# A change to a kernel

A Trainium2 kernel in raw Bass. Each change is traced through the code before it is run; then its result is given, and at the end why.

## The inputs

The reference program's inputs, by name, type and shape:

~~~text
x: float32 [4, 512, 128]
ctx_1024: float32 [4, 154, 128]
mask_Bx1xSxS2_if1: int32 [4, 1, 512, 154]
L0_xattn_w_sim: float32 [384]
L0_xattn_b_sim: float32 [1]
L0_xattn_W_qv: float32 [512, 128]
L0_xattn_b_qv: float32 [128]
L0_ffn_Wg: float32 [128, 8]
L0_ffn_bg: float32 [8]
L0_ffn_W0: float32 [8, 128, 512]
L0_ffn_b0: float32 [8, 512]
L0_ffn_W1: float32 [8, 128, 512]
L0_ffn_b1: float32 [8, 512]
L0_ffn_W2: float32 [8, 512, 128]
L0_ffn_b2: float32 [8, 128]
L1_xattn_Wv: float32 [8, 8]
L1_xattn_Wk: float32 [8, 8]
L1_xattn_Wq: float32 [8, 8]
L1_xattn_Wo: float32 [128, 128]
L1_xattn_bo: float32 [128]
L1_ffn_wg: float32 [128, 8]
L1_ffn_W1: float32 [8, 128, 512]
L1_ffn_b1: float32 [8, 512]
L1_ffn_W2: float32 [8, 512, 128]
L1_ffn_b2: float32 [8, 128]
L2_xattn_ln_gamma: float32 [128]
L2_xattn_ln_beta: float32 [128]
L2_xattn_w_q: float32 [128, 1024]
L2_xattn_w_kv: float32 [128, 2048]
L2_xattn_w_out: float32 [1024, 128]
L2_xattn_b_out: float32 [128]
L2_xattn_gate: float32 [1]
L2_ffn_wg: float32 [128, 8]
L2_ffn_w1: float32 [8, 128, 256]
L2_ffn_w2: float32 [8, 256, 128]
L3_xattn_w_q: float32 [128, 1024]
L3_xattn_w_k: float32 [128, 1024]
L3_xattn_w_v: float32 [128, 1024]
L3_xattn_w_o: float32 [1024, 128]
L3_ffn_W_router: float32 [128, 8]
L3_ffn_b_router: float32 [8]
L3_ffn_W1: float32 [8, 128, 512]
L3_ffn_b1: float32 [8, 512]
L3_ffn_W2: float32 [8, 512, 128]
L3_ffn_b2: float32 [8, 128]
~~~

## The kernel

This version passes the check below. Parts that the changes do not touch are left out, as marked.

~~~python
import concourse.bass as bass
from concourse import mybir
from contextlib import ExitStack
def xattn_moe_stack(nc, t, out):
    F32, F32R, BF16 = mybir.dt.float32, mybir.dt.float32r, mybir.dt.bfloat16
    U32, I32 = mybir.dt.uint32, mybir.dt.int32
    ALU, ACT, AX = mybir.AluOpType, mybir.ActivationFunctionType, mybir.AxisListType
    B, S, D = t["x"].shape
    SK = t["ctx_1024"].shape[1]
    P = 128
    TB = S // P
    NT = B * TB
    KC = 2
    CK = SK // KC
    E = t["L0_ffn_Wg"].shape[1]
    HEADS = 16
# ... lines 17 to 21 left out
    FFN = [
        dict(w1="L0_ffn_W1", w0="L0_ffn_W0", w2="L0_ffn_W2", wg="L0_ffn_Wg", bg="L0_ffn_bg", b2="L0_ffn_b2", act=ACT.Silu),
        dict(w1="L1_ffn_W1", w0=None, w2="L1_ffn_W2", wg="L1_ffn_wg", bg=None, b2="L1_ffn_b2", act=ACT.Gelu),
        dict(w1="L2_ffn_w1", w0=None, w2="L2_ffn_w2", wg="L2_ffn_wg", bg=None, b2=None, act=ACT.Gelu),
        dict(w1="L3_ffn_W1", w0=None, w2="L3_ffn_W2", wg="L3_ffn_W_router", bg="L3_ffn_b_router", b2="L3_ffn_b2", act=ACT.Relu),
# ... lines 27 to 43 stand in the diff
    def one(i):
        return slice(i, i + 1) if isinstance(i, int) else bass.ds(i, 1)
    with ExitStack() as ctx:
        def sb(name, shape, dt=F32):
            return ctx.enter_context(nc.sbuf_tensor(name, shape, dt))
        def sem(name):
            return ctx.enter_context(nc.semaphore(name))
        x_tok = sb("x_tok", [P, NT, D])
        xn_tok = sb("xn_tok", [P, NT, D])
        xnT = sb("xnT", [P, B * S])
        acc = sb("acc", [P, B * S])
# ... lines 55 to 60 left out
        ones = sb("ones", [P, P])
        tri = sb("tri", [P, P])
        iota8 = sb("iota8", [P, E])
# ... lines 64 to 69 stand in the diff
        ctxT = sb("ctxT", [P, B * SK])
        mask_f = sb("mask_f", [P, SK])
        mask_bf = sb("mask_bf", [P, NT, SK], BF16)
        maskT = sb("maskT", [CK, KC, B * S], BF16)
# ... lines 74 to 100 left out
        mask_room = mask_bf[:, :, :].rearrange("p n s -> p (n s)").bitcast(F32)
        hqT, xhq = mask_room[:, 0:S], mask_room[:, S:2 * S]
# ... lines 103 to 121 stand in the diff
        bg = sb("bg", [P, 2, E])
        b2 = sb("b2", [E, 3, D])
# ... lines 124 to 136 left out
        cTf = xn_tok[0:E, :, :].rearrange("p n d -> p (n d)")
        cT = sb("cT", [LO + E, B * S], F32R)
# ... lines 139 to 149 stand in the diff
        ps = ctx.enter_context(nc.psum_tensor("ps", [P, 8, 512], F32))
        in_x = sem("in_x")
        in_ctx = sem("in_ctx")
        in_vec = sem("in_vec")
        in_mask = sem("in_mask")
        in_ffn = sem("in_ffn")
        in_l1 = sem("in_l1")
        zeroed = sem("zeroed")
        const_g = sem("const_g")
        const_v = sem("const_v")
        vec = sem("vec")
        ctxT_ps = sem("ctxT_ps"); ctxT_ok = sem("ctxT_ok")
        bias_ps = sem("bias_ps"); bias_ok = sem("bias_ok")
        mb_ok = sem("mb_ok"); mt_ps = sem("mt_ps"); mt_ok = sem("mt_ok")
        gate_ok = sem("gate_ok")
        ln_var = sem("ln_var"); ln_rstd = sem("ln_rstd"); ln_ok = sem("ln_ok")
        xT_ps = sem("xT_ps"); xT_ok = sem("xT_ok")
        x_new = sem("x_new"); accT_ps = sem("accT_ps")
        z_pre = sem("z_pre"); z_cps = sem("z_cps"); z_c = sem("z_c")
        z_sc = sem("z_sc"); z_mx = sem("z_mx"); z_mT = sem("z_mT"); z_nm = sem("z_nm"); z_bm = sem("z_bm")
# ... lines 170 to 178 stand in the diff
        f_lg = sem("f_lg"); f_d = sem("f_d"); f_e = sem("f_e"); f_oh = sem("f_oh"); f_rank = sem("f_rank")
        f_comb = sem("f_comb"); f_cps = sem("f_cps"); f_cf = sem("f_cf"); f_c = sem("f_c")
        f_ips = sem("f_ips"); f_init = sem("f_init")
# ... lines 182 to 188 stand in the diff
            return slice(b * S, (b + 1) * S)
        def tiles(b):
            return slice(b * TB, (b + 1) * TB)
# ... lines 192 to 196 left out
        def _(sp):
            for b in range(B):
                sp.dma_start(x_tok[:, tiles(b), :], x_d[b]).then_inc(in_x, 16)
            sp.dma_start(w_sim[:, :], t["L0_xattn_w_sim"].rearrange("(a p) -> p a", a=3), allow_slow_non_contiguous=True).then_inc(in_vec, 16)
            sp.dma_start(b_sim[:, :], t["L0_xattn_b_sim"].rearrange("(p a) -> p a", a=1).broadcast_to([P, 1])).then_inc(in_vec, 16)
# ... lines 202 to 206 left out
            sp.dma_start(gate[:, :], t["L2_xattn_gate"].rearrange("(p a) -> p a", a=1).broadcast_to([P, 1])).then_inc(in_vec, 16)
# ... lines 208 to 217 left out
            dh, rows = ATT[1]["dh"], ATT[1]["rows"]
# ... lines 219 to 222 left out
            for j in range(4):
                for g in range(4):
                    h = 4 * g + j
                    sp.dma_start(woP[rows * j:rows * j + dh, g, :],
                                 t["L1_xattn_Wo"][:, dh * h:dh * h + dh].rearrange("e d -> d e"), allow_slow_non_contiguous=True).then_inc(in_l1, 16)
            def load_expert(f, u, e):
                n = f["nc"]
                for name, dst in (("w1", w1_s[u]), ("w0", w0_s[u])):
                    if f[name]:
                        sp.dma_start(dst[:, 0:n * P].rearrange("p (a f) -> p a f", a=1),
                                     t[f[name]].rearrange("e p f -> p e f")[:, one(e), :]).then_inc(f_w[u], 16)
                sp.dma_start(w2_s[u][:, 0:n, :].rearrange("p (a c) d -> p a c d", a=1),
                             t[f["w2"]].rearrange("e (c p) d -> p e c d", p=P)[:, one(e), :, :]).then_inc(f_w[u], 16)
            for l, f in enumerate(FFN[:NL_FFN]):
                wait(sp, f_y, KB[l])
                load_expert(f, 0, 0)
                load_expert(f, 1, 1)
                with sp.Fori(0, E // 2 - 1) as i:
                    for u in range(2):
                        sp.wait_ge(f_y, i * (2 * B) + (KB[l] + B * (u + 1)))
                        load_expert(f, u, i * 2 + (2 + u))
            for b in range(B):
# ... lines 245 to 250 stand in the diff
                pool.memset(wP[n][:, :], 0.0)
            pool.memset(woP[:, :, :], 0.0).then_inc(zeroed, 1)
            pool.dma_start(ctx_tok[:, :, :], t["ctx_1024"].rearrange("b (c p) d -> p (b c) d", p=CK)).then_inc(in_ctx, 16)
# ... lines 254 to 263 left out
            pool.affine_select(out=tri[:, :], in_=tri[:, :], compare_op=ALU.is_ge, fill=0.0, base=0,
                               pattern=[[1, P]], channel_multiplier=-1)
            pool.affine_select(out=selh_src[:, :, :], in_=selh_src[:, :, :], compare_op=ALU.not_equal, fill=1.0, base=0,
                               pattern=[[-1, 4], [0, CK]], channel_multiplier=1)
            pool.affine_select(out=sel_src[:, :, :], in_=sel_src[:, :, :], compare_op=ALU.not_equal, fill=1.0, base=0,
                               pattern=[[-1, E], [0, P]], channel_multiplier=1).then_inc(const_g, 1)
# ... lines 270 to 286 stand in the diff
                    src = [t["L2_xattn_w_q"].rearrange("p (g c) -> p g c", c=P), kv[0], kv[1],
                           t["L2_xattn_w_out"].rearrange("(g p) e -> p g e", p=P)]
                else:
# ... lines 290 to 299 stand in the diff
            for s in range(N_SUB):
                l = s // 2
# ... lines 302 to 309 left out
                if s % 2 == 0 and l:
                    with pool.Fori(1, ATT[l]["ng"]) as g:
# ... lines 312 to 317 stand in the diff
                act.wait_ge(ctxT_ps, m + 1)
                copy_(ctxT[:, m * 2 * SK:(m + 1) * 2 * SK], ps[:, m, 0:2 * SK], ctxT_ok)
            act.wait_ge(bias_ps, 1)
            copy_(biasT[:, :], ps[:, 2, 0:P], bias_ok)
# ... lines 322 to 328 left out
            def xT(s):
                for b in range(B):
                    act.wait_ge(xT_ps, B * s + b + 1)
                    if s == 4:
                        act.activation(xnT[:, bsl(b)], ps[:, b, :], ACT.Identity, bias=beta[:, 0:1], scale=gamma[:, 0:1]).then_inc(xT_ok, 1)
                    else:
                        copy_(xnT[:, bsl(b)], ps[:, b, :], xT_ok)
            def attention0():
                act.wait_ge(z_cps, 1)
                copy_(cj[:, :], ps[0:CK, 4, 0:B * KC], z_c, bias=b_sim[0:CK, 0:1])
                for b in range(B):
                    act.wait_ge(z_mT, b + 1)
                    act.activation(nm0[:, bsl(b)], ps[0:1, 6, :], ACT.Copy, scale=-1.0).then_inc(z_nm, 1)
                    act.wait_ge(z_bps, b + 1)
                    act.activation(nbmax[:, b:b + 1], ps[:, 7, 0:1], ACT.Copy, scale=-1.0).then_inc(z_nb, 1)
                    act.wait_ge(z_nb, b + 1)
                    act.activation(eb[:, tiles(b)], mx0b[:, tiles(b)], ACT.Exp, bias=nbmax[:, b:b + 1]).then_inc(z_eb, 1)
                act.wait_ge(z_c, 1)
                for b in range(B):
# ... lines 348 to 350 left out
                    for c in range(KC):
                        n = b * KC + c
                        act.activation(prob[b % 2][:, c, :], ps[0:CK, 2 * (b % 2) + c, :], ACT.Exp, bias=cj[:, n:n + 1]).then_inc(z_p, 1)
# ... lines 354 to 356 left out
            def y_out(b):
                act.wait_ge(z_y, b + 1)
# ... lines 359 to 385 stand in the diff
                act.wait_ge(f_d, l + 1)
                if l == 1:
                    act.activation(dexp[:, :, :], dexp[:, :, :], ACT.Exp).then_inc(f_e, 1)
                else:
                    act.activation(r_e[:, :], r_d[:, :], ACT.Exp).then_inc(f_e, 1)
# ... lines 391 to 398 left out
                with act.Fori(0, E // 2) as i:
                    for k in range(2 * B):
                        u, K = k // B, KB[l] + k
                        act.wait_ge(f_wps, i * (2 * B) + (K + 1))
                        wait(act, f_yd, i * (2 * B) + (K if k == 0 else K - 1))
                        copy_(wrep[:, k % 2, :], ps[:, 6 + k % 2, :], f_wr)
                        for c in range(n):
                            A = AB[l] + n * k + c
                            act.wait_ge(f_h, i * (2 * B * n) + (A + 1))
                            if f["w0"]:
                                wait(act, f_hd, i * (2 * B * n) + (A - c if k == 0 and c < 2 else A - 1))
                                dst, src = gS[:, c % 2, :], ps[:, c % 2, :]
                            else:
                                dst, src = hT[k % 2][:, c, :], ps[:, c, :]
                            if l == 2:
                                act.activation(dst, src, f["act"]).then_inc(f_a, 1)
                            else:
                                act.activation(dst, src, f["act"], bias=b1_slot[u][:, c:c + 1]).then_inc(f_a, 1)
            for s in range(N_SUB):
# ... lines 418 to 422 left out
                elif s == 0:
                    attention0()
                else:
# ... lines 426 to 431 stand in the diff
                ins.then_inc(vec, 1)
                dve.wait_ge(vec, step[0])
            dve.wait_ge(const_g, 7)
# ... lines 435 to 453 stand in the diff
                    link(dve.tensor_tensor(xn_tok[:, tb, :], src[:, tb, :], mean, ALU.add))
                    link(dve.tensor_tensor(ln_sq[:, :, :], xn_tok[:, tb, :], xn_tok[:, tb, :], ALU.mult))
                    link(dve.tensor_reduce(ln_v[:, tb], ln_sq[:, :, :], AX.X, ALU.add))
                    dve.tensor_scalar(ln_v[:, tb], ln_v[:, tb], 1.0 / D, EPS, ALU.mult, ALU.add).then_inc(ln_var, 1)
# ... lines 458 to 461 left out
                    dve.tensor_tensor(xn_tok[:, tb, :], xn_tok[:, tb, :], r, ALU.mult).then_inc(ln_ok, 1)
                    dve.wait_ge(ln_ok, B * j + b + 1)
            def finish(s):
                for b in range(B):
                    dve.wait_ge(accT_ps, B * s + b + 1)
                    dve.tensor_tensor(x_tok[:, tiles(b), :], x_tok[:, tiles(b), :],
                                      ps[:, 6 + b % 2, :].rearrange("p (n d) -> p n d", n=TB), ALU.add).then_inc(x_new, 1)
                    dve.wait_ge(x_new, B * s + b + 1)
            def mask_bias():
                dve.wait_ge(in_mask, 16)
                for n in range(NT):
                    link(dve.tensor_scalar(mask_f[:, :], mask_i[:, n, :], 0.0, None, ALU.not_equal))
                    link(dve.tensor_reduce(row_any[:, n:n + 1], mask_f[:, :], AX.X, ALU.max))
# ... lines 475 to 480 stand in the diff
                for b in range(B):
                    dve.wait_ge(z_sc, b + 1)
                    link(dve.tensor_reduce(mx0[:, tiles(b)], ps[:, 0:TB, 0:SK], AX.X, ALU.max))
                    dve.tensor_scalar(mx0b[:, tiles(b)], mx0[:, tiles(b)], b_sim[:, 0:1], None, ALU.add).then_inc(z_mx, 1)
                    dve.wait_ge(z_nm, b + 1)
                    dve.tensor_reduce(bmax[:, b:b + 1], ps[0:1, 6, :], AX.X, ALU.max).then_inc(z_bm, 1)
                    dve.wait_ge(z_hps, b + 1)
                    link(dve.reciprocal(hc_r[:, b:b + 1], ps[:, 7, 2:3]))
                    dve.tensor_tensor(hc[:, b:b + 1], ps[:, 7, 4:5], hc_r[:, b:b + 1], ALU.mult).then_inc(z_hc, 1)
                dve.wait_ge(z_hc, B)
                for b in range(B):
                    dve.wait_ge(z_o, b + 1)
                    wait(dve, z_y, b)
                    link(dve.reciprocal(rsum[:, :], ps[:, 5, :]))
                    link(dve.tensor_tensor(hqT, ps[:, 4, :], rsum[:, :], ALU.mult))
                    dve.tensor_tensor(xhq, hqT, xnT[:, bsl(b)], ALU.mult)
# ... lines 497 to 540 stand in the diff
                f = FFN[l]
                dve.wait_ge(f_lg, l + 1)
# ... lines 543 to 548 left out
                for n in range(NT):
                    ins = dve.max(m8[:, n, :], lg[:, n, :])
                link(ins)
                for n in range(NT):
                    ins = dve.max_index(ix8[:, n, :], m8[:, n, :], lg[:, n, :])
# ... lines 554 to 591 left out
            def ffn(l):
# ... lines 593 to 599 left out
                with dve.Fori(0, E // 2) as i:
# ... lines 601 to 608 left out
                    def y_acc(k):
                        K = KB[l] + k
                        dve.wait_ge(f_y, i * (2 * B) + (K + 1))
                        dve.wait_ge(f_wr, i * (2 * B) + (K + 1))
                        dve.tensor_tensor(yw[:, :], ps[:, 4 + k % 2, :], wrep[:, k % 2, :], ALU.mult).then_inc(f_ym, 1)
                        dve.wait_ge(f_ym, i * (2 * B) + (K + 1))
                        dve.tensor_tensor(acc[:, bsl(k % B)], acc[:, bsl(k % B)], yw[:, :], ALU.add).then_inc(f_yd, 1)
                        dve.wait_ge(f_yd, i * (2 * B) + (K + 1))
                    for k in range(2 * B):
                        if f["w0"]:
                            for c in range(n):
                                A = AB[l] + n * k + c
                                dve.wait_ge(f_a, i * (2 * B * n) + (A + 1))
                                bias = b0_slot[k // B][:, c:c + 1]
                                dve.scalar_tensor_tensor(out=hT[k % 2][:, c, :], in0=ps[:, 2 + c % 2, :], scalar=bias,
                                                         in1=gS[:, c % 2, :], op0=ALU.add, op1=ALU.mult).then_inc(f_hd, 1)
                        if k:
                            y_acc(k - 1)
                    y_acc(2 * B - 1)
            j = 0
# ... lines 629 to 634 stand in the diff
                    layer_norm(j, xn_tok)
                    j += 1
                if s % 2:
                    ffn(s // 2)
                elif s == 0:
                    attention0()
                else:
                    attention(s // 2)
# ... lines 643 to 648 stand in the diff
            for m in range(2):
                for n in range(4):
                    last = pe.transpose(ps[:, m, n * CK:(n + 1) * CK], ctx_tok[:, 4 * m + n, :], ident[0:CK, 0:CK])
# ... lines 652 to 674 left out
            def finish(s, sem_, base):
                for b in range(B):
                    pe.wait_ge(sem_, base + (b + 1 if s % 2 else B))
                    if b >= 2:
                        pe.wait_ge(x_new, B * s + b - 1)
                    for k in range(TB):
                        last = pe.transpose(ps[:, 6 + b % 2, k * P:(k + 1) * P], acc[:, b * S + k * P:b * S + (k + 1) * P], ident[:, :])
                    last.then_inc(accT_ps, 1)
            def attention0():
# ... lines 684 to 688 left out
                for b in range(B):
                    keys = slice(b * SK, (b + 1) * SK)
# ... lines 691 to 713 left out
                def scores(b):
                    if b >= 2:
                        pe.wait_ge(z_p, KC * (b - 1))
                    for c in range(KC):
                        n = b * KC + c
                        bank = ps[0:CK, 2 * (b % 2) + c, :]
                        mm(bank, keys0[:, n * CK:(n + 1) * CK], xnT[:, bsl(b)], start=True, stop=False)
                        last = mm(bank, selh[0:1, 0, :], nm0[:, bsl(b)], start=False, stop=True)
                    last.then_inc(z_s, 1)
                scores(0)
                for b in range(B):
                    if b + 1 < B:
                        scores(b + 1)
                    pe.wait_ge(z_p, KC * (b + 1))
                    wait(pe, z_f, b)
# ... lines 729 to 734 left out
                    wait(pe, z_acc, b)
                    for k, feat in enumerate((xnT[:, bsl(b)], hqT, xhq, xhc[:, :])):
                        last = mm(ps[:, 7, :], w_qv[:, k, :], feat, start=(k == 0), stop=(k == 3))
# ... lines 738 to 824 stand in the diff
                n = f["nc"]
                pe.wait_ge(xT_ok, B * (2 * l + 2))
                for k in range(NT):
                    last = mm(ps[:, 5, k * E:(k + 1) * E], xnT[:, k * P:(k + 1) * P], wg[:, l, :], start=True, stop=True)
                last.then_inc(f_lg, 1)
                if l == 1:
# ... lines 831 to 833 left out
                    mm(ps[:, 6, 0:NT * E], ones[:, :], cum[0][:, :, :], start=False, stop=True).then_inc(f_rank, 1)
# ... lines 835 to 850 left out
                with pe.Fori(0, E // 2) as i:
# ... lines 852 to 871 left out
                    def down(k):
                        u, K = k // B, KB[l] + k
                        wait(pe, f_yd, i * (2 * B) + (K if k == 0 else K - 1))
                        for c in range(n):
                            A = AB[l] + n * k + c
                            pe.wait_ge(f_hd if f["w0"] else f_a, i * (2 * B * n) + (A + 1))
                            last = mm(ps[:, 4 + k % 2, :], w2_s[u][:, c, :], hT[k % 2][:, c, :], start=(c == 0), stop=(c == n - 1))
                        last.then_inc(f_y, 1)
# ... lines 880 to 884 left out
            for s in range(N_SUB):
                l = s // 2
                xT(s)
                if s % 2:
                    ffn(l)
# ... lines 890 to 902 stand in the diff
def kernel(**inputs):
    import numpy as _np
# ... lines 905 to 908 left out
    for name, value in inputs.items():
# ... lines 910 to 917 left out
~~~

## The check

Each version is built for the chip and then run in the instruction-level simulator with its race detector on. The run must end, and the outputs must be finite and agree with the reference within bounds. A version can fail by a data race, a semaphore race, a deadlock, NaN or inf, wrong values, a read of memory that it has not written, or a refusal by the build. The simulator fills memory that was never written with NaN and refuses most reads of bytes that still belong to an earlier tile. The race detector takes semaphore waits and drains, with what follows from them, as order. Queue order serves between TensorE's matmuls and transposes, except in the row-tile case below; on another engine it does not order a compute instruction's write after an earlier compute instruction's read, whatever the distance. It also counts as data races, when nothing orders them, two engines on one PSUM bank and 32-partition quadrant, reads included; two matmuls from different row tiles of one tiling mode into one bank and quadrant; and two Pool instructions in which different Q7 cores both read or both write the same 16 partitions, the cores being counted from each operand's start partition. A wait on an engine's compute instruction covers its earlier compute instructions. Most reads of SBUF or PSUM bytes last written under another tensor's name are refused, padding included.

## Change 1, to the kernel above

~~~diff
--- before.py
+++ after.py
@@ -27,17 +27,30 @@
     ]
     for f in FFN:
         f["nc"] = t[f["w1"]].shape[2] // P
-    KB = [l * E * B for l in range(5)]
-    AB = [sum(f["nc"] for f in FFN[:l]) * E * B for l in range(5)]
+    KB = [1 + l * E * B for l in range(5)]
+    AB = [1 + sum(f["nc"] for f in FFN[:l]) * E * B for l in range(5)]
     WB = [sum(3 if f["w0"] else 2 for f in FFN[:l]) * 16 * (E // 2) for l in range(5)]
     ATT = [None, dict(hg=4, dh=8, scale=D ** -0.5), dict(hg=2, dh=64, scale=64 ** -0.5), dict(hg=2, dh=64, scale=64 ** -0.5)]
     for a in ATT[1:]:
         a["ng"] = HEADS // a["hg"]
         a["rows"] = P // a["hg"]
         a["nh"] = a["hg"] // 2
-    GB = [0, 0, 4, 12, 20]
-    UB = [0, 0] + [B * HEADS * l for l in (1, 2, 3)]
-    MB = [0, 0, 4 * 16, 4 * 16 + 8 * 8, 4 * 16 + 16 * 8]
+        a["nj"] = 1 if a["hg"] == 4 else 2
+        a["jobs"] = [("q", j, b) for b in range(B) for j in range(a["nj"])] + \
+                    [("k", j, m) for m in range(2) for j in range(a["nj"])] + [("v", 0, 0), ("v", 0, 1)]
+    def before(count):
+        out_, n = [0, 1], 1
+        for a in ATT[1:]:
+            n += count(a) * a["ng"]
+            out_.append(n)
+        return out_
+    GB = before(lambda a: 1)
+    OB = before(lambda a: B)
+    UB = before(lambda a: B * a["hg"])
+    MB = before(lambda a: B * TB * a["nh"])
+    JB = before(lambda a: len(a["jobs"]))
+    AW = [0, 0] + [16 * n for n in (4 * 3, 4 * 3 + 8 * 5)]
+    HB = before(lambda a: len(a["jobs"]) - 2)
     def wait(eng, sem, value):
         if not isinstance(value, int) or value > 0:
             eng.wait_ge(sem, value)
@@ -64,6 +77,8 @@
         ident_bf = sb("ident_bf", [P, P], BF16)
         sel_all = sb("sel_all", [LO + E, E, P], F32R)
         sel_slot = [sb(f"sel_slot{u}", [LO + E, P], F32R) for u in range(2)]
+        rep_i = sb("rep_i", [P, 3], I32)
+        neg_lo = sb("neg_lo", [P, 3])
         selh_src = sb("selh_src", [4, 4, CK])
         selh = sb("selh", [4, 4, CK], F32R)
         ctx_tok = sb("ctx_tok", [CK, B * KC, D])
@@ -103,19 +118,23 @@
         xhc = sb("xhc", [P, S])
         wP = [sb(f"wP{n}", [P, 4 * P]) for n in range(3)]
         woP = sb("woP", [P, 4, P])
-        wq_s = sb("wq_s", [P, P])
-        wk_s = sb("wk_s", [P, P])
+        wq_s = sb("wq_s", [P, 2, 2, 64])
+        wk_s = sb("wk_s", [P, 2, 2, 64])
         wv_s = sb("wv_s", [P, P])
         wo_s = sb("wo_s", [P, P])
-        q_r = sb("q_r", [P, B * S], F32R)
-        kz = {4: sb("kz4", [P, 4, B * SK]), 2: sb("kz2", [P, 2, B * SK])}
-        kz_r = {4: sb("kz4_r", [P, 4, B * SK], F32R), 2: sb("kz2_r", [P, 2, B * SK], F32R)}
+        q_s = sb("q_s", [P, 2, B * S], F32R)
+        q_h = sb("q_h", [P, 2, S], F32R)
+        kz_h = sb("kz_h", [P, 2 * SK], F32R)
+        kz = sb("kz", [P, 4, B * SK], F32R)
+        k_hi = sb("k_hi", [P, 2, B * SK], F32R)
+        k_lo = sb("k_lo", [P, 2, B * SK], F32R)
         v_room = sb("v_room", [P, B * KC, P])
         v = v_room[0:CK, :, :]
         mx = sb("mx", [P, B, TB, 4])
         nm = sb("nm", [4, B * S], F32R)
-        prob_room = [sb(f"prob{n}", [P, KC, S]) for n in range(2)]
-        prob = [r[0:CK, :, :] for r in prob_room]
+        h_room = sb("h_room", [P, 2 * 4 * S])
+        p_room = sb("p_room", [P, 4 * KC * S])
+        prob = [r[0:CK, n * KC * S:(n + 1) * KC * S].rearrange("p (c s) -> p c s", c=KC) for r in (p_room, h_room) for n in range(4)]
         rsum = sb("rsum", [P, S])
         oT = sb("oT", [P, S])
         wg = sb("wg", [P, 4, E])
@@ -139,11 +158,9 @@
         w1_s = [sb(f"w1_s{u}", [P, 4 * P]) for u in range(2)]
         w0_s = [v_room[:, 4 * u:4 * u + 4, :].rearrange("p c f -> p (c f)") for u in range(2)]
         w2_s = [sb(f"w2_s{u}", [P, 4, D]) for u in range(2)]
-        h_room = sb("h_room", [P, 2 * 4 * S])
         hT = [h_room[:, n * 4 * S:(n + 1) * 4 * S].rearrange("p (c s) -> p c s", c=4) for n in range(2)]
-        q = h_room[:, 0:B * S]
         mask_i = h_room[:, 0:NT * SK].bitcast(I32).rearrange("p (n s) -> p n s", n=NT)
-        gS = prob_room[0]
+        gS = p_room[:, 0:2 * S].rearrange("p (c s) -> p c s", c=2)
         wrep = sb("wrep", [P, 2, S])
         sel_src = wrep[0:LO + E, :, :].rearrange("p a s -> p (a s)").rearrange("p (e c) -> p e c", e=E)
         yw = rsum
@@ -170,9 +187,7 @@
         z_bps = sem("z_bps"); z_nb = sem("z_nb"); z_eb = sem("z_eb"); z_hps = sem("z_hps"); z_hc = sem("z_hc")
         z_s = sem("z_s"); z_p = sem("z_p"); z_o = sem("z_o"); z_f = sem("z_f"); z_y = sem("z_y"); z_acc = sem("z_acc")
         a_w = sem("a_w"); a_wo = sem("a_wo")
-        a_qps = sem("a_qps"); a_q = sem("a_q"); a_qr = sem("a_qr")
-        a_kps = sem("a_kps"); a_k = sem("a_k"); a_kr = sem("a_kr")
-        a_vps = sem("a_vps"); a_v = sem("a_v")
+        a_pj = sem("a_pj"); a_hi = sem("a_hi"); a_pd = sem("a_pd")
         a_mps = sem("a_mps"); a_m = sem("a_m"); a_nps = sem("a_nps"); a_n = sem("a_n")
         a_s = sem("a_s"); a_p = sem("a_p"); a_pv = sem("a_pv"); a_o = sem("a_o")
         a_y = sem("a_y"); a_acc = sem("a_acc"); a_zero = sem("a_zero"); a_fin = sem("a_fin")
@@ -182,7 +197,7 @@
         f_w = [sem("f_w0"), sem("f_w1")]
         f_sel = sem("f_sel"); f_wps = sem("f_wps"); f_wr = sem("f_wr")
         f_h = sem("f_h"); f_a = sem("f_a"); f_hd = sem("f_hd"); f_y = sem("f_y"); f_yd = sem("f_yd")
-        a_rs = sem("a_rs"); f_init2 = sem("f_init2"); f_ym = sem("f_ym")
+        a_rs = sem("a_rs"); l1_rep = sem("l1_rep"); f_init2 = sem("f_init2"); f_ym = sem("f_ym")
         out_sem = sem("out_sem")
         block = ctx.enter_context(nc.Block())
         def bsl(b):
@@ -245,6 +260,9 @@
                 sp.wait_ge(x_new, B * (N_SUB - 1) + b + 1)
                 sp.dma_start(out_d[b], x_tok[:, tiles(b), :]).then_inc(out_sem, 16)
             sp.wait_ge(out_sem, 16 * B)
+        def start_at_one(eng, sems):
+            for s_ in sems:
+                eng.sem_inc(s_, 1)
         @block.gpsimd
         def _(pool):
             for n in range(3):
@@ -270,17 +288,18 @@
             pool.wait_ge(const_g, 5)
             pool.affine_select(out=sel_src[:, :, :], in_=sel_src[:, :, :], compare_op=ALU.not_equal, fill=1.0, base=-LO,
                                pattern=[[-1, E], [0, P]], channel_multiplier=1).then_inc(const_g, 1)
-            for hg in (4, 2):
-                pool.memset(kz[hg][:, :, :], 0.0)
+            for n in range(3):
+                pool.iota(rep_i[:, n:n + 1], [[1, 1]], base=0, channel_multiplier=1)
             pool.memset(acc[:, :], 0.0).then_inc(const_g, 1)
             def rstd(j):
                 for b in range(B):
                     pool.wait_ge(ln_var, B * j + b + 1)
                     pool.tensor_tensor(ln_r[:, tiles(b)], ln_v[:, tiles(b)], mhalf[:, tiles(b)], ALU.pow).then_inc(ln_rstd, 1)
             def group_weights(l):
-                a, G = ATT[l], GB[l]
+                a = ATT[l]
                 if l == 1:
                     pool.wait_ge(in_l1, 16 * (3 * HEADS + 16))
+                    pool.wait_ge(l1_rep, 1)
                     src = [w[:, :].rearrange("p (g c) -> p g c", g=4) for w in wP] + [woP[:, :, :]]
                 elif l == 2:
                     kv = t["L2_xattn_w_kv"].rearrange("p (m g c) -> m p g c", m=2, c=P)
@@ -290,10 +309,16 @@
                     src = [t[f"L3_xattn_w_{m}"].rearrange("p (g c) -> p g c", c=P) for m in "qkv"] + \
                           [t["L3_xattn_w_o"].rearrange("(g p) e -> p g e", p=P)]
                 def load(g):
-                    wait(pool, a_vps, g * 2 + 2 * G)
-                    for dst, s in zip((wq_s, wk_s, wv_s), src):
-                        pool.dma_start(dst[:, :].rearrange("p (a c) -> p a c", a=1), s[:, one(g), :]).then_inc(a_w, 16)
-                    wait(pool, a_y, g * B + B * G)
+                    pool.wait_ge(a_pj, g * len(a["jobs"]) + JB[l])
+                    for n, dst in enumerate((wq_s, wk_s)):
+                        if l == 1:
+                            pool.dma_start(dst[:, :, :, :].rearrange("p (a j) r c -> p a (j r c)", a=1)[:, :, 0:P], src[n][:, one(g), :]).then_inc(a_w, 16)
+                        else:
+                            for r in range(2):
+                                pool.dma_start(dst[:, :, r, :].rearrange("p (a j) c -> p a j c", a=1),
+                                               src[n][:, one(g), :].rearrange("p a (j c) -> p a j c", j=2)).then_inc(a_w, 16)
+                    pool.dma_start(wv_s[:, :].rearrange("p (a c) -> p a c", a=1), src[2][:, one(g), :]).then_inc(a_w, 16)
+                    pool.wait_ge(a_y, g * B + OB[l])
                     pool.dma_start(wo_s[:, :].rearrange("p (a c) -> p a c", a=1), src[3][:, one(g), :]).then_inc(a_wo, 16)
                 return load
             j = 0
@@ -312,6 +337,7 @@
                         load(g)
         @block.scalar
         def _(act):
+            start_at_one(act, (f_wr, f_a, a_hi, a_n, a_p))
             def copy_(out_, in_, sem_, **kw):
                 return act.activation(out_, in_, ACT.Identity, **kw).then_inc(sem_, 1)
             for m in range(2):
@@ -359,27 +385,32 @@
                 copy_(acc[:, bsl(b)], ps[:, 7, :], z_acc, bias=b_qv[:, 0:1])
             def attention(l):
                 a = ATT[l]
-                hg, rows, NU = a["hg"], a["rows"], B * a["hg"]
+                hg, NU, jobs = a["hg"], B * a["hg"], a["jobs"]
                 with act.Fori(0, a["ng"]) as g:
+                    for n, (kind, j, b) in enumerate(jobs[:-2]):
+                        act.wait_ge(a_pj, g * len(jobs) + (JB[l] + n + 1))
+                        if kind == "q":
+                            if n >= 2:
+                                act.wait_ge(a_pd, g * len(jobs) + (JB[l] + n - 1))
+                            dst, src = q_h[:, n % 2, :], ps[:, n % 4, :]
+                        else:
+                            if l == 1:
+                                act.wait_ge(a_pd, g * len(jobs) + (JB[l] + n))
+                            dst = kz_h[:, :] if l == 1 else k_hi[:, j, b * 2 * SK:(b + 1) * 2 * SK]
+                            src = ps[:, n % 4, 0:2 * SK]
+                        act.activation(dst, src, ACT.Identity).then_inc(a_hi, 1)
+                    def maxima(b):
+                        act.wait_ge(a_nps, g * B + (OB[l] + b + 1))
+                        act.activation(nm[0:hg, bsl(b)], ps[0:hg, 6, :], ACT.Copy, scale=-1.0).then_inc(a_n, 1)
+                    maxima(0)
                     for b in range(B):
-                        act.wait_ge(a_qps, g * B + (B * GB[l] + b + 1))
-                        copy_(q[:, bsl(b)], ps[:, b, :], a_q)
-                    for m in range(2):
-                        act.wait_ge(a_kps, g * 2 + (2 * GB[l] + m + 1))
+                        act.wait_ge(a_pv, g * B + (OB[l] + max(b - 1, 0)))
                         for j in range(hg):
-                            r = slice(rows * j, rows * j + rows)
-                            last = act.activation(kz[hg][r, j, m * 2 * SK:(m + 1) * 2 * SK], ps[r, 4 + m, 0:2 * SK], ACT.Identity)
-                        last.then_inc(a_k, 1)
-                    for m in range(2):
-                        act.wait_ge(a_vps, g * 2 + (2 * GB[l] + m + 1))
-                        copy_(v[:, 4 * m:4 * m + 4, :], ps[0:CK, 6 + m, :].rearrange("p (n c) -> p n c", n=4), a_v)
-                    for b in range(B):
-                        act.wait_ge(a_nps, g * B + (B * GB[l] + b + 1))
-                        act.activation(nm[0:hg, bsl(b)], ps[0:hg, 6, :], ACT.Copy, scale=-1.0).then_inc(a_n, 1)
-                    for u in range(NU):
-                        act.wait_ge(a_s, g * NU + (UB[l] + u + 1))
-                        wait(act, a_pv, g * NU + (UB[l] + max(u - 1, 0)))
-                        act.activation(prob[u % 2][:, :, :], ps[0:CK, 2 * (u % 2):2 * (u % 2) + 2, :], ACT.Exp, scale=a["scale"]).then_inc(a_p, 1)
+                            u = b * hg + j
+                            if j == hg - 1 and b + 1 < B:
+                                maxima(b + 1)
+                            act.wait_ge(a_s, g * NU + (UB[l] + u + 1))
+                            act.activation(prob[(b % 2) * hg + j][:, :, :], ps[0:CK, 2 * (u % 2):2 * (u % 2) + 2, :], ACT.Exp, scale=a["scale"]).then_inc(a_p, 1)
             def ffn(l):
                 f = FFN[l]
                 n = f["nc"]
@@ -426,6 +457,7 @@
                     attention(s // 2)
         @block.vector
         def _(dve):
+            start_at_one(dve, (f_yd, f_ym, f_hd, a_pd, a_m, a_o, a_rs, a_acc))
             step = [0]
             def link(ins):
                 step[0] += 1
@@ -435,19 +467,20 @@
             dve.tensor_copy(sel_all[:, :, :], sel_src[:, :, :])
             dve.tensor_copy(selh[:, :, :], selh_src[:, :, :])
             dve.tensor_copy(ident_bf[:, :], ident[:, :])
-            for hg in (4, 2):
-                dve.tensor_copy(kz_r[hg][:, :, :], kz[hg][:, :, :])
+            for j in range(4):
+                dve.tensor_copy(kz[:, j, :], acc[:, 0:B * SK])
+            for n, bit in enumerate((3, 4, 6)):
+                link(dve.tensor_scalar(rep_i[:, n:n + 1], rep_i[:, n:n + 1], bit, 1, ALU.logical_shift_right, ALU.bitwise_and))
+            link(dve.tensor_copy(neg_lo[:, :], rep_i[:, :]))
+            link(dve.tensor_scalar(neg_lo[:, :], neg_lo[:, :], -1.0, None, ALU.mult))
             link(dve.tensor_copy(cT[:, :], acc[0:LO + E, :]))
             dve.wait_ge(in_vec, 16 * 9)
             link(dve.tensor_scalar(w2rep[:, :], ones[:, :], w_sim[:, 1:2], None, ALU.mult))
             dve.sem_inc(const_v, 1)
-            for b in range(B):
-                dve.wait_ge(in_x, 16 * B)
+            dve.wait_ge(in_x, 16 * B)
             def layer_norm(j, src, scaled=False):
                 for b in range(B):
                     tb = tiles(b)
-                    if b == 0 and j == 0:
-                        pass
                     link(dve.tensor_reduce(ln_s[:, tb], src[:, tb, :], AX.X, ALU.add))
                     link(dve.tensor_scalar(ln_s[:, tb], ln_s[:, tb], -1.0 / D, None, ALU.mult))
                     mean = ln_s[:, tb].rearrange("p (n a) -> p n a", a=1).broadcast_to([P, TB, D])
@@ -475,6 +508,13 @@
                     link(dve.tensor_scalar(row_neg[:, n:n + 1], row_any[:, n:n + 1], -NEG, None, ALU.mult))
                     dve.tensor_scalar(mask_bf[:, n, :], mask_f[:, :], 1.0, row_neg[:, n:n + 1], ALU.subtract, ALU.mult).then_inc(mb_ok, 1)
                     dve.wait_ge(mb_ok, n + 1)
+            def replicate_columns():
+                dve.wait_ge(in_l1, 16 * (3 * HEADS + 16))
+                for w in wP[0:2]:
+                    cols = w[:, :].rearrange("p (h r o) -> p h r o", r=4, o=8)
+                    for r in range(1, 4):
+                        ins = dve.tensor_copy(cols[:, :, r, :], cols[:, :, 0, :])
+                ins.then_inc(l1_rep, 1)
             def attention0():
                 dve.wait_ge(ctxT_ok, 2)
                 dve.tensor_scalar(keys0[:, :], ctxT[:, :], w_sim[:, 2:3], w_sim[:, 0:1], ALU.mult, ALU.add).then_inc(z_pre, 1)
@@ -497,44 +537,64 @@
                     dve.tensor_scalar(xhc[:, :], xnT[:, bsl(b)], hc[:, b:b + 1], None, ALU.mult).then_inc(z_f, 1)
             def attention(l):
                 a = ATT[l]
-                hg, NU, NM = a["hg"], B * a["hg"], B * a["nh"] * 2
+                hg, nh, rows, jobs = a["hg"], a["nh"], a["rows"], a["jobs"]
+                NM = B * TB * nh
                 dve.memset(acc[:, :], 0.0).then_inc(a_zero, 1)
                 dve.wait_ge(a_zero, l)
                 with dve.Fori(0, a["ng"]) as g:
+                    for n, (kind, j, b) in enumerate(jobs):
+                        h = n if n < len(jobs) - 2 else None
+                        if kind == "v":
+                            dve.wait_ge(a_pj, g * len(jobs) + (JB[l] + n + 1))
+                            dve.tensor_copy(v[:, 4 * b:4 * b + 4, :], ps[0:CK, n % 4, :].rearrange("p (n c) -> p n c", n=4)).then_inc(a_pd, 1)
+                            continue
+                        dve.wait_ge(a_hi, g * (len(jobs) - 2) + (HB[l] + n + 1))
+                        ks = slice(b * 2 * SK, (b + 1) * 2 * SK)
+                        if kind == "q":
+                            m = 0 if l == 1 else 2
+                            ins = dve.scalar_tensor_tensor(out=q_s[:, j, bsl(b)], in0=q_h[:, n % 2, :].bitcast(F32), scalar=neg_lo[:, m:m + 1],
+                                                           in1=ps[:, n % 4, :], op0=ALU.mult, op1=ALU.add)
+                        elif l == 1:
+                            for i in range(hg):
+                                r = slice(rows * i, rows * i + rows)
+                                ins = dve.scalar_tensor_tensor(out=kz[r, i, ks], in0=kz_h[r, :].bitcast(F32), scalar=neg_lo[r, 1:2],
+                                                               in1=ps[r, n % 4, 0:2 * SK], op0=ALU.mult, op1=ALU.add)
+                        else:
+                            ins = dve.tensor_tensor(k_lo[:, j, ks], ps[:, n % 4, 0:2 * SK], k_hi[:, j, ks].bitcast(F32), ALU.subtract)
+                        ins.then_inc(a_pd, 1)
+                    def maxima(b):
+                        for n in range(TB * nh):
+                            dve.wait_ge(a_mps, g * NM + (MB[l] + b * TB * nh + n + 1))
+                            k, h = n // nh, n % nh
+                            dve.tensor_reduce(mx[:, b, k, 2 * h:2 * h + 2], ps[:, 6, 0:2 * SK].rearrange("p (h s) -> p h s", h=2),
+                                              AX.X, ALU.max).then_inc(a_m, 1)
+                    def normalise(b):
+                        dve.wait_ge(a_pv, g * B + (OB[l] + b + 1))
+                        dve.reciprocal(rsum[:, :], ps[:, 5, :]).then_inc(a_rs, 1)
+                        dve.wait_ge(a_rs, g * B + (OB[l] + b + 1))
+                        dve.tensor_tensor(oT[:, :], ps[:, 4, :], rsum[:, :], ALU.mult).then_inc(a_o, 1)
+                    def add_up(b):
+                        dve.wait_ge(a_y, g * B + (OB[l] + b + 1))
+                        dve.wait_ge(a_acc, g * B + (OB[l] + b))
+                        dve.tensor_tensor(acc[:, bsl(b)], acc[:, bsl(b)], ps[:, 7, :], ALU.add).then_inc(a_acc, 1)
+                    maxima(0)
                     for b in range(B):
-                        dve.wait_ge(a_q, g * B + (B * GB[l] + b + 1))
-                        dve.tensor_copy(q_r[:, bsl(b)], q[:, bsl(b)]).then_inc(a_qr, 1)
-                    for m in range(2):
-                        dve.wait_ge(a_k, g * 2 + (2 * GB[l] + m + 1))
-                        dve.tensor_copy(kz_r[hg][:, :, m * 2 * SK:(m + 1) * 2 * SK], kz[hg][:, :, m * 2 * SK:(m + 1) * 2 * SK]).then_inc(a_kr, 1)
-                    n = 0
-                    for b in range(B):
-                        for h in range(a["nh"]):
-                            for w in range(2):
-                                dve.wait_ge(a_mps, g * NM + (MB[l] + n + 1))
-                                bk = 2 * (n % 2)
-                                dve.tensor_reduce(mx[:, b, 2 * w:2 * w + 2, 2 * h:2 * h + 2],
-                                                  ps[:, bk:bk + 2, 0:2 * SK].rearrange("p k (h s) -> p k h s", h=2),
-                                                  AX.X, ALU.max).then_inc(a_m, 1)
-                                n += 1
-                    for b in range(B):
-                        dve.wait_ge(a_pv, g * NU + (UB[l] + hg * (b + 1)))
-                        link_o(dve.reciprocal(rsum[:, :], ps[:, 5, :]), g * B + (B * GB[l] + b + 1))
-                        dve.tensor_tensor(oT[:, :], ps[:, 4, :], rsum[:, :], ALU.mult).then_inc(a_o, 1)
-                        dve.wait_ge(a_y, g * B + (B * GB[l] + b + 1))
-                        if_prev = g * B + (B * GB[l] + b)
-                        wait(dve, a_acc, if_prev)
-                        dve.tensor_tensor(acc[:, bsl(b)], acc[:, bsl(b)], ps[:, 7, :], ALU.add).then_inc(a_acc, 1)
-                dve.wait_ge(a_acc, B * (GB[l] + a["ng"]))
+                        if b + 1 < B:
+                            maxima(b + 1)
+                        if b >= 2:
+                            add_up(b - 2)
+                        if b >= 1:
+                            normalise(b - 1)
+                    add_up(B - 2)
+                    normalise(B - 1)
+                    add_up(B - 1)
+                dve.wait_ge(a_acc, OB[l + 1])
                 for b in range(B):
                     if l == 1:
                         dve.tensor_scalar(acc[:, bsl(b)], acc[:, bsl(b)], bo1[:, 0:1], None, ALU.add).then_inc(a_fin, 1)
                     elif l == 2:
                         dve.wait_ge(gate_ok, 1)
                         dve.tensor_scalar(acc[:, bsl(b)], acc[:, bsl(b)], bo2[:, 0:1], tgate[:, 0:1], ALU.add, ALU.mult).then_inc(a_fin, 1)
-            def link_o(ins, value):
-                ins.then_inc(a_rs, 1)
-                dve.wait_ge(a_rs, value)
             def wide(ap):
                 return ap.rearrange("p (n a) -> p n a", a=1).broadcast_to([P, NT, E])
             def routing(l):
@@ -629,6 +689,7 @@
             for s in range(N_SUB):
                 if s == 1:
                     mask_bias()
+                    replicate_columns()
                 layer_norm(j, x_tok, scaled=(s == 2))
                 j += 1
                 if s == 4:
@@ -643,6 +704,7 @@
                 finish(s)
         @block.tensor
         def _(pe):
+            start_at_one(pe, (f_wps, f_h, f_y, a_pj, a_mps, a_nps, a_s, a_pv, a_y))
             mm = pe.matmul
             pe.wait_ge(const_g, 7)
             pe.wait_ge(in_ctx, 16)
@@ -738,87 +800,103 @@
                     last.then_inc(z_y, 1)
             def attention(l):
                 a = ATT[l]
-                hg, rows, nh = a["hg"], a["rows"], a["nh"]
-                NU, NM, G = B * hg, B * nh * 2, GB[l]
+                hg, rows, nh, jobs = a["hg"], a["rows"], a["nh"], a["jobs"]
+                NU, NM, NJ = B * hg, B * TB * nh, len(jobs)
                 pe.wait_ge(xT_ok, B * (2 * l + 1))
                 if l == 1:
                     pe.wait_ge(mt_ok, B * KC)
+                nw = 3 if l == 1 else 5
                 with pe.Fori(0, a["ng"]) as g:
-                    pe.wait_ge(a_w, g * 48 + 48 * (G + 1))
-                    wait(pe, a_p, g * NU + UB[l])
-                    for b in range(B):
-                        mm(ps[:, b, :], wq_s[:, :], xnT[:, bsl(b)], start=True, stop=True).then_inc(a_qps, 1)
-                    wait(pe, a_o, g * B + B * G)
-                    for m in range(2):
-                        mm(ps[:, 4 + m, 0:2 * SK], wk_s[:, :], ctxT[:, m * 2 * SK:(m + 1) * 2 * SK], start=True, stop=True).then_inc(a_kps, 1)
-                    wait(pe, a_acc, g * B + B * G)
-                    wait(pe, a_n, g * B + B * G)
-                    for m in range(2):
-                        for n in range(4):
-                            last = mm(ps[0:CK, 6 + m, n * P:(n + 1) * P], ctxT[:, (4 * m + n) * CK:(4 * m + n + 1) * CK], wv_s[:, :], start=True, stop=True)
-                        last.then_inc(a_vps, 1)
-                    pe.wait_ge(a_qr, g * B + (B * G + B))
-                    pe.wait_ge(a_kr, g * 2 + (2 * G + 2))
-                    n = 0
-                    for b in range(B):
-                        for h in range(nh):
-                            for w in range(2):
-                                if n >= 2:
-                                    pe.wait_ge(a_m, g * NM + (MB[l] + n - 1))
-                                for k in range(2):
-                                    tile = b * TB + 2 * w + k
-                                    bank = ps[:, 2 * (n % 2) + k, 0:2 * SK]
-                                    last = mm(bank.rearrange("p (h s) -> p h s", h=2), q_r[:, tile * P:(tile + 1) * P],
-                                              kz_r[hg][:, 2 * h:2 * h + 2, b * SK:(b + 1) * SK], start=True, stop=(l != 1))
-                                    if l == 1:
-                                        last = mm(bank.rearrange("p (h s) -> p h s", h=2), ident_bf[:, :],
-                                                  mask_bf[:, tile:tile + 1, :].broadcast_to([P, 2, SK]), start=False, stop=True)
-                                last.then_inc(a_mps, 1)
-                                n += 1
-                    pe.wait_ge(a_m, g * NM + (MB[l] + NM))
-                    pe.wait_ge(a_v, g * 2 + (2 * G + 2))
-                    for b in range(B):
-                        if b:
-                            pe.wait_ge(a_n, g * B + (B * G + b))
+                    pe.wait_ge(a_w, g * (16 * nw) + (AW[l] + 16 * nw))
+                    pe.wait_ge(a_p, g * NU + UB[l])
+                    for n, (kind, j, b) in enumerate(jobs):
+                        if n >= 4:
+                            pe.wait_ge(a_pd, g * NJ + (JB[l] + n - 3))
+                        wq, wk = (w[:, :, :, :].rearrange("p j r c -> p j (r c)")[:, j, :] for w in (wq_s, wk_s))
+                        if kind == "q":
+                            last = mm(ps[:, n % 4, :], wq, xnT[:, bsl(b)], start=True, stop=True)
+                        elif kind == "k":
+                            last = mm(ps[:, n % 4, 0:2 * SK], wk, ctxT[:, b * 2 * SK:(b + 1) * 2 * SK], start=True, stop=True)
+                        else:
+                            for i in range(4):
+                                last = mm(ps[0:CK, n % 4, i * P:(i + 1) * P], ctxT[:, (4 * b + i) * CK:(4 * b + i + 1) * CK], wv_s[:, :], start=True, stop=True)
+                        last.then_inc(a_pj, 1)
+                    def for_maxima(b, n):
+                        M = b * TB * nh + n
+                        k, h = n // nh, n % nh
+                        tile = b * TB + k
+                        if n == 0 and b:
+                            pe.wait_ge(a_n, g * B + (OB[l] + b))
+                        if M:
+                            pe.wait_ge(a_m, g * NM + (MB[l] + M))
+                        keys = slice(b * SK, (b + 1) * SK)
+                        if l == 1:
+                            bank = ps[:, 6, 0:2 * SK].rearrange("p (h s) -> p h s", h=2)
+                            mm(bank, q_s[:, 0, tile * P:(tile + 1) * P], kz[:, 2 * h:2 * h + 2, keys], start=True, stop=False)
+                            last = mm(bank, ident_bf[:, :], mask_bf[:, tile:tile + 1, :].broadcast_to([P, 2, SK]), start=False, stop=True)
+                        else:
+                            for j in range(2):
+                                last = mm(ps[:, 6, j * SK:(j + 1) * SK], q_s[:, j, tile * P:(tile + 1) * P], k_hi[:, j, keys], start=True, stop=True)
+                        last.then_inc(a_mps, 1)
+                    def maxima_rows(b):
+                        pe.wait_ge(a_m, g * NM + (MB[l] + (b + 1) * TB * nh))
                         for k in range(TB):
                             last = pe.transpose(ps[0:hg, 6, k * P:(k + 1) * P], mx[:, b, k, 0:hg], ident[:, :])
                         last.then_inc(a_nps, 1)
-                    def scores(u):
-                        b, j = u // hg, u % hg
+                    def scores(b, j):
+                        u = b * hg + j
                         if u >= 2:
                             pe.wait_ge(a_p, g * NU + (UB[l] + u - 1))
-                        pe.wait_ge(a_n, g * B + (B * G + b + 1))
+                        if j == 0:
+                            pe.wait_ge(a_n, g * B + (OB[l] + b + 1))
                         for c in range(KC):
                             n = b * KC + c
+                            ks = slice(n * CK, (n + 1) * CK)
                             bank = ps[0:CK, 2 * (u % 2) + c, :]
-                            mm(bank, kz[hg][:, j, n * CK:(n + 1) * CK], q[:, bsl(b)], start=True, stop=False)
                             if l == 1:
+                                mm(bank, kz[:, j, ks], q_s[:, 0, bsl(b)], start=True, stop=False)
                                 mm(bank, ident_bf[0:CK, 0:CK], maskT[:, c, bsl(b)], start=False, stop=False)
+                            else:
+                                mm(bank, k_hi[:, j, ks], q_s[:, j, bsl(b)], start=True, stop=False)
+                                mm(bank, k_lo[:, j, ks], q_s[:, j, bsl(b)], start=False, stop=False)
                             last = mm(bank, selh[0:hg, j, :], nm[0:hg, bsl(b)], start=False, stop=True)
                         last.then_inc(a_s, 1)
-                    def values(u):
-                        b, j = u // hg, u % hg
-                        r = slice(rows * j, rows * j + rows)
-                        pe.wait_ge(a_p, g * NU + (UB[l] + u + 1))
-                        if j == 0:
-                            wait(pe, a_o, g * B + (B * G + b))
-                        for c in range(KC):
-                            mm(ps[r, 4, :], v[:, b * KC + c, r], prob[u % 2][:, c, :], start=(c == 0), stop=(c == KC - 1))
-                        for c in range(KC):
-                            last = mm(ps[r, 5, :], ones[0:CK, 0:rows], prob[u % 2][:, c, :], start=(c == 0), stop=(c == KC - 1))
+                    def values(b):
+                        pe.wait_ge(a_p, g * NU + (UB[l] + (b + 1) * hg))
+                        pe.wait_ge(a_o, g * B + (OB[l] + b))
+                        for bank in (4, 5):
+                            for c in range(KC):
+                                for j in range(hg):
+                                    r = slice(rows * j, rows * j + rows)
+                                    w = v[:, b * KC + c, r] if bank == 4 else ones[0:CK, 0:rows]
+                                    last = mm(ps[r, bank, :], w, prob[(b % 2) * hg + j][:, c, :], start=(c == 0), stop=(c == KC - 1))
                         last.then_inc(a_pv, 1)
                     def project(b):
-                        pe.wait_ge(a_o, g * B + (B * G + b + 1))
-                        pe.wait_ge(a_wo, g * 16 + 16 * (G + 1))
-                        wait(pe, a_acc, g * B + (B * G + b))
+                        pe.wait_ge(a_o, g * B + (OB[l] + b + 1))
+                        pe.wait_ge(a_wo, g * 16 + 16 * GB[l])
+                        pe.wait_ge(a_acc, g * B + (OB[l] + b))
                         mm(ps[:, 7, :], wo_s[:, :], oT[:, :], start=True, stop=True).then_inc(a_y, 1)
-                    for u in range(NU):
-                        scores(u)
-                        if u:
-                            values(u - 1)
-                        if u > hg and u % hg == 1:
-                            project(u // hg - 1)
-                    values(NU - 1)
+                    pe.wait_ge(a_pd, g * NJ + (JB[l] + NJ))
+                    pe.wait_ge(a_n, g * B + OB[l])
+                    for n in range(TB * nh):
+                        for_maxima(0, n)
+                    maxima_rows(0)
+                    for b in range(B):
+                        for j in range(hg):
+                            if b + 1 < B:
+                                for_maxima(b + 1, 2 * j)
+                            scores(b, j)
+                            if b + 1 < B:
+                                for_maxima(b + 1, 2 * j + 1)
+                            if j == 0:
+                                if b >= 2:
+                                    project(b - 2)
+                                if b >= 1:
+                                    values(b - 1)
+                        if b + 1 < B:
+                            maxima_rows(b + 1)
+                    project(B - 2)
+                    values(B - 1)
                     project(B - 1)
             def ffn(l):
                 f = FFN[l]
@@ -890,13 +968,12 @@
                     finish(s, f_yd, KB[l + 1] - B)
                 elif s == 0:
                     attention0()
-                    mask_done = True
                     finish(0, z_acc, 0)
                     if N_SUB > 1:
                         mask_transposes()
                 else:
                     attention(l)
-                    finish(s, *((a_fin, B * (l - 1)) if l < 3 else (a_acc, B * (GB[l] + ATT[l]["ng"]) - B)))
+                    finish(s, *((a_fin, B * (l - 1)) if l < 3 else (a_acc, OB[4] - B)))
 NL_FFN = 4
 N_SUB = 8
 IB = {0: 0, 1: 1, 3: 2}
~~~

### Trace

1. Hunks in order.
 - Constants: `KB`, `AB`, `GB`, `OB`, `UB`, `MB`, `JB`, `HB` now start at 1; `AW` starts at 0; a job list per layer.
 - New `rep_i`, `neg_lo`; `wq_s`, `wk_s` widen to [P,2,2,64]; `q_r`, `kz4`, `kz2` and their F32R twins give way to `q_s`, `q_h`, `kz_h`, `kz`, `k_hi`, `k_lo`; `prob` becomes eight views over `p_room` and `h_room`; `gS` views `p_room`.
 - Semaphores `a_pj`, `a_hi`, `a_pd`, `l1_rep` replace the per-projection ones; `start_at_one` adds 1 to 22 of them.
 - Pool: iota instead of the kz memsets, new weight loads.
 - ACT, DVE, PE attention rewritten: jobs in banks 0-3, maxima in 6, values in 4 and 5, projection in 7.
 - The `finish` base of layer 3 uses `OB`.

2. Sizes. `ps` banks give S=512, TB=4; `ctx_tok[:, 4 * m + n, :]` over two m gives B=4. `mask_i` in `h_room` limits SK to 256. Added bytes per partition: 16384+4096+16384+2048+24 plus 136·SK; removed: 8192+8192+1024 plus 192·SK. Growth is 21528-56·SK, 7192 at SK=256. The full list of tensors is left out, so no total can be formed; this stays open.

3. Does every semaphore whose waits use a shifted base get its 1, from its own engine? ACT: `f_wr, f_a, a_hi, a_n, a_p`. DVE: `f_yd, f_ym, f_hd, a_pd, a_m, a_o, a_rs, a_acc`. PE: `f_wps, f_h, f_y, a_pj, a_mps, a_nps, a_s, a_pv, a_y`. Each is otherwise incremented on that same engine in the printed lines. FFN 0: SP waits `f_y` ≥ KB[0]=1, met by the start; ACT's first `f_yd` wait is 1, met. Last: `KB[l + 1] - B + b + 1` is the final count at b=3. `a_wo` and `a_w` are not shifted: `16 * GB[1]`=16 is the first load, and `AW`=[0,0,192,832] matches 3·4·16 and a further 5·8·16. Left-out FFN lines using KB with another semaphore cannot be checked.

4. `neg_lo`. The iotas precede the acc memset that Pool marks with `const_g`; DVE waits for 7. Shift and mask in place, then cast, then times -1, each under `link`. Bits 3, 4, 6 give -1 or -0. Initial `kz` copies read zeroed `acc`, and 4·SK fits 2048 columns. The copies precede linked instructions, so their completion is covered.

5. Does the algebra hold? Layer 1: `replicate_columns` copies the 8 columns of each head into r=1..3, so row 32h+8r+o repeats o. q is low where bit 3 is set (`m = 0`), k low where bit 4 is set: the four r give hi·hi, lo·hi, hi·lo, lo·lo. `kz` rows outside head i stay zero. Layers 2 and 3: q rows 64-127 are low (bit 6), and `k_hi` plus `k_lo` complete the product. The maxima use only `k_hi`, but the same `nm` enters numerator and denominator, so it cancels.

6. Could `l1_rep` deadlock? DVE increments it at s=1 after `mask_bias`. Pool waits for it in `group_weights(1)`; the printed `if s % 2 == 0 and l` places the loop at s=2, and an s=2 call comes after DVE's s=1. The call itself lies in left-out lines.

7. Jobs, layer 1 (8) and layer 2 (14). Bank n%4: `pe.wait_ge(a_pd, ... n - 3)` means job n-4 is done, and DVE follows ACT through `a_hi`, so both readers have left. Jobs 0-3 of group g wait `a_p` ≥ g·NU+UB, all older exponentials. `q_h`: ACT at n=2 waits JB+1, job 0 done; at n=7, JB+6, job 5 done. n=0,1 of the next group follow `a_pj`, which follows PE's wait on `a_pd` for all NJ. `kz_h`: JB+n is job n-1. Each DVE instruction has one PSUM input, and the `neg_lo[r, 1:2]` scalar starts in the same quadrant as `kz_h[r]`. Weight reload waits for `a_pj` of all earlier jobs; `wq_s` in layer 1 is loaded and read only in 0:128.

8. Maxima, bank 6. M=5: `a_m` ≥ MB+5, five reductions done. Transposes wait (b+1)·TB·nh; `for_maxima(b+1, 0)` waits `a_n` OB+b+1, ACT's read done. The next group's M=0 follows `a_n` g·B+OB. Indices 2j, 2j+1 reach 7 for hg=4 and 3 for hg=2, matching TB·nh.

9. Deadlock between ACT and PE? ACT at j=hg-1 runs `maxima(b + 1)` before the last exponential. PE must reach `maxima_rows(b+1)` first: scores u=b·hg+hg-1 needs `a_p` UB+u-1, the first u-1 exponentials, and ACT has finished u. PE then transposes and ACT proceeds. Of the exponentials, `scores(b+1,0)` needs only those through (b,hg-2). No cycle here.

10. DVE and PE at the tail. DVE order: max(1); max(2), norm(0); max(3), add(0), norm(1); add(1), norm(2); add(2), norm(3), add(3). PE: values(0) in b=1; project(0), values(1) in b=2; project(1), values(2) in b=3; project(2), values(3), project(3). project(1) needs `a_o` OB+2 and `a_acc` OB+1, both met by norm(1) after add(0); project(3) needs add(2) and norm(3), also in time.

11. Does DVE overwrite `rsum` or `oT` too early? Its queue does not order a write after a read. norm(b) follows add(b-1), which waits `a_y` from project(b-1), which waited `a_o` of norm(b-1). Across groups, add(3) does it.

12. Values: both c=0 writes per j start before c=1, so groups are interleaved in one bank. The Trainium skill's PSUM page clears bits per bank and written quadrant; slices of 32 or 64 partitions are whole quadrants, so partial sums survive. Both inputs start at partition 0, one row tile.

13. `prob` reuse: ACT at b waits `a_pv` OB+b-1, so values(b-2) is done. `h_room` views 4-7 are used only when hg=4, b odd, long after DVE read `mask_i`; FFN 0's reads of `hT` and `gS` precede through PE. Names stay the same tensor. `v_room`: FFN 0's `w0_s` reads precede `a_pj`.

14. Weighing. No fault is found in the printed lines. Residual risks are the space total, the left-out uses of KB and the int32 shift operands. The riskiest new access is ACT and DVE sharing `q_h` and bank n%4, closed by `a_hi` and `act.wait_ge(a_pd, g * len(jobs) + (JB[l] + n - 1))`. The forecast is a pass.

Verdict before the run: it passes the check (chance of passing: 75 in 100).

### Result

The version passed the check.

## Why change 1 passed

A near version failed with a data race:

~~~text
PsumBankConflict: PSUM bank conflict (core 0): Activation READ(ps) and the earlier PE WRITE(ps) both use PSUM bank 6, partitions 0-31, and nothing orders them: the earlier instruction is PE instruction #749 and engine Activation is only synchronized with PE instructions through #747.
Prior Instruction I-4961 :  PE Matmult out=[dt.float32@ps_set+3072:[[4096, 128], [1, 308]]] in=[dt.bfloat16@mask_bf_set+616:[[2464, 128], [0, 2], [1, 154]], dt.bfloat16@ident_bf_set:[[128, 128], [1, 128]]] start_tensor_calc=False stop_tensor_calc=True tile_size=(128, 128) tile_position=(0, 0)  update:S[a_mps]++1
[cut]
~~~

From that version to this one:

~~~diff
--- before.py
+++ after.py
@@ -826,4 +826,6 @@
                         k, h = n // nh, n % nh
                         tile = b * TB + k
+                        if n == 0 and b:
+                            pe.wait_ge(a_n, g * B + (OB[l] + b))
                         if M:
                             pe.wait_ge(a_m, g * NM + (MB[l] + M))
~~~

The weak place is PSUM bank 6. DVE reduces score maxima there, PE transposes them back into it, and ACT reads the result in `maxima(b)`. PE calls `for_maxima(b + 1, 2 * j)` before `scores(b, j)`, so the `a_n` wait inside `scores` comes too late to protect that read.

The line that holds it is `pe.wait_ge(a_n, g * B + (OB[l] + b))`, taken at `n == 0 and b`. In layer 1, first trip, tile set 1, it asks for 1+1=2: the starting 1 plus ACT's increment after reading tile set 0.

The near version lacks exactly this. Its message names the mask matmul at `ps_set+3072` (6·512, bank 6) with `mask_bf_set+616`. With SK=154 that is tile 4, which n=0 and n=1 of `b`=1 share (`k = n // nh`, nh=2); n=1 comes after the `a_n` wait in `scores(0, 0)`, so this is `for_maxima(1, 0)`, PE #749. ACT was ordered only through #747, likely the last transpose. The remaining wait, `a_m` at M=8, counts eight DVE reductions that finished before the transposes, so it says nothing of ACT's read. That matmul also writes columns 0-307 of the bank whose `ps[0:hg, 6, :]` ACT reads.

The deciding rule, two engines unordered on one bank and quadrant, stands in the message and the check; the PSUM page describes it as a hardware error. The near version on a chip: not run.

The trace in hindsight. Step 8 decided it: "`for_maxima(b+1, 0)` waits `a_n` OB+b+1, ACT's read done" is the line whose absence raced. Step 14 ranked `q_h` and the job banks as riskiest, while the near run broke in bank 6.

Step 3 is false in "Each is otherwise incremented on that same engine in the printed lines": no increment of `f_wps` or `f_h` is printed. Step 12 is wrong in "both c=0 writes per j start before c=1": `for bank in (4, 5)` is the outermost loop, so bank 5's c=0 writes follow bank 4's c=1 writes. Within each bank all c=0 writes do precede c=1, so its conclusion stands.

The pass settles step 2's open space total (SK is 154 by the message, so growth is 21528-8624=12904 bytes per partition) and, for the build and simulator, the int32 shifts. Steps 3 and 6 leaned on left-out lines, for the other uses of KB and the `group_weights(1)` call.

To carry over. When the next tile's matmuls are moved ahead of a wait and share a PSUM bank and 32-partition quadrant with another engine's read, check that the first of them waits for that reader's own increment, for one on a later compute instruction or an explicit drain of its engine, or for an increment made after a wait on one of these; a count from an earlier reader of the bank does not cover it.
